# A change to a kernel

A Trainium2 kernel in raw Bass. Each change is traced through the code before it is run; then its result is given, and at the end why.

## The inputs

From the reference program:

~~~python
kernel_name = 'mk_xattn_seq_d2_seqx_r4_15ef7e'
~~~

The reference program's inputs, by name, type and shape:

~~~text
x: float32 [2, 512, 512]
ctx_2048: float32 [2, 1024, 512]
mask_Bx1xSxS2_ff0: float32 [2, 1, 512, 1024]
L0_xattn_Wq: float32 [512, 512]
L0_xattn_bq: float32 [512]
L0_xattn_Wk: float32 [512, 128]
L0_xattn_bk: float32 [128]
L0_xattn_Wv: float32 [512, 128]
L0_xattn_bv: float32 [128]
L0_xattn_Wo: float32 [512, 512]
L0_xattn_bo: float32 [512]
L0_xattn_gamma: float32 [512]
L0_xattn_beta: float32 [512]
L1_xattn_ln1_scale: float32 [512]
L1_xattn_ln1_offset: float32 [512]
L1_xattn_wq1: float32 [512, 2048]
L1_xattn_bq1: float32 [2048]
L1_xattn_wk1: float32 [512, 2048]
L1_xattn_bk1: float32 [2048]
L1_xattn_wv1: float32 [512, 2048]
L1_xattn_bv1: float32 [2048]
L1_xattn_wo1: float32 [2048, 512]
L1_xattn_bo1: float32 [512]
L1_xattn_bias_k1: float32 [1, 1, 16, 128]
L1_xattn_bias_v1: float32 [1, 1, 16, 128]
L1_xattn_ln2_scale: float32 [512]
L1_xattn_ln2_offset: float32 [512]
L1_xattn_wq2: float32 [512, 2048]
L1_xattn_bq2: float32 [2048]
L1_xattn_wk2: float32 [512, 2048]
L1_xattn_bk2: float32 [2048]
L1_xattn_wv2: float32 [512, 2048]
L1_xattn_bv2: float32 [2048]
L1_xattn_wo2: float32 [2048, 512]
L1_xattn_bo2: float32 [512]
L1_xattn_bias_k2: float32 [1, 1, 16, 128]
L1_xattn_bias_v2: float32 [1, 1, 16, 128]
L1_xattn_ln_mlp_scale: float32 [512]
L1_xattn_ln_mlp_offset: float32 [512]
L1_xattn_w_fc1: float32 [512, 2048]
L1_xattn_b_fc1: float32 [2048]
L1_xattn_w_fc2: float32 [2048, 512]
L1_xattn_b_fc2: float32 [512]
~~~

## The kernel

This version passes the check below. Parts that the changes do not touch are left out, as marked.

~~~python
from contextlib import ExitStack
import numpy as np
import concourse.bass as bass
from concourse import mybir
F32 = mybir.dt.float32
F32R = mybir.dt.float32r
BF16 = mybir.dt.bfloat16
F16 = mybir.dt.float16
ALU = mybir.AluOpType
ACT = mybir.ActivationFunctionType
AX = mybir.AxisListType
P = 128
B, L, S, D = 2, 512, 1024, 512
CT, LT, ST = D // P, L // P, S // P
# ... lines 15 to 17 left out
PAIRS = HEADS // 2
F = 2048
FPAIRS = F // 256
SCALE0 = HD ** -0.5
SCALE1 = KD ** -0.5
assert HD == 16
EPS0, EPS1 = 1e-6, 1e-5
Q_ORDER = (0, 0, 1, 1, 0, 2)
K_ORDER = (0, 1, 0, 1, 2, 0)
STACK = HD * len(Q_ORDER)
KVP = KVH // 2
UNIT = 2 * GROUPS
UNITS0 = KVP * LT
STEPS0 = UNITS0 * UNIT
RING = 2 * GROUPS
STEPS = 2 * LT
P_Q = (2, 3, 4, 5)
ROWS_OF_UNIT = (0, 0, 0, 1, 1, 1, 2, 1, 1, 2, 1, 1, 2, 1, 1, 1)
assert sum(ROWS_OF_UNIT) == LAYERS * PAIRS and len(ROWS_OF_UNIT) == UNITS0
U_PROJ0, U_MLP = 6, 2 * FPAIRS
U_B = U_PROJ0 + LT + U_MLP
M_K0, M_K1, M_V, M_START0 = (0, 1), (2, 3), (4, 5), 6
S_Q0, S_Q1, S_V2, S_V3, S_T, M_START = 0, 1, 2, 7, (3, 5, 8, 10), 12
V2, V3, PV0, Q0, K0, OUT0 = 0, 1, 2, 3, (4, 5), (6, 7, 8, 9)
Q1, K1, PV1, OUT1, V, M_PAIR = 10, (11, 13), 12, (14, 15, 16, 17), (18, 19), 20
L_V2, L_V3, L_PV0, L_T0, L_T1, L_OUT0, L_T2, L_T3 = 0, 1, 2, 3, 5, (7, 8, 9, 10), 11, 13
L_K0, L_PV1, L_OUT1, L_K1, L_V, M_LAST = (15, 17), 16, (18, 19, 20, 21), (22, 23), (24, 25), 26
E_V2, E_V3, E_PV0, E_T0, E_T1, E_OUT0, E_T2, E_T3 = 0, 1, 2, 3, 5, (7, 8, 9, 14), 10, 12
E_PV1, E_OUT1, M_END = 15, (16, 17, 18, 19), 20
M_S = [M_START0, M_START0 + M_START - 2 + PAIRS * M_PAIR - M_PAIR + M_LAST]
M_LOOP = [m + M_START - 2 for m in M_S]
M_TAIL = [m + (PAIRS - 1) * M_PAIR for m in M_LOOP]
M_B = M_TAIL[-1] + M_END
RING1 = 4
F_Q0, F_K0, F_Q1, F_K1 = 0, (1, 2), 3, (4, 5)
FS_K0, FS_K1, FS_Q0, FS_Q1 = (0, 1), (2, 3), 4, 5
F_PAIR, V_PAIR = 6, 4
X_LAYER = HEADS - 2
QK_B = 1 + LAYERS * PAIRS + FPAIRS // 2
V_B = LAYERS * PAIRS
VO_B = 2 * LAYERS * PAIRS + FPAIRS
ROWS = 2 + LAYERS
TURNS = 1 + LAYERS
TURN_ORDER = (2, 3, 0, 1)
PASSES = ((0, 0), (0, 1), (1, 0))
def build(nc, d):
    with ExitStack() as ctx:
        sems = {}
# ... lines 66 to 72 stand in the diff
            made = []
            for i in range(n):
                made.append(nc.alloc_sbuf_tensor_at(name if n == 1 else f"{name}{i}", shape, dt, offset=at[0]))
                at[0] += (size + 31) // 32 * 32
            return made[0] if n == 1 else made
        ctxT = sb("ctxT", [P, CT, S], F32R, 2)
        hT = sb("hT", [P, CT, L], F32R, 2)
        aT0 = nc.alloc_sbuf_tensor_at("aT0", [P, KVP, L], F32, offset=at[0] - 2 * CT * L * 4)
        w0o = nc.alloc_sbuf_tensor_at("w0o", [P, KVP, D], F32, offset=at[0] - CT * L * 4)
        bvr = nc.alloc_sbuf_tensor_at("bvr", [LAYERS * PAIRS, 2, 256], F32, offset=at[0])
        x_res = sb("x_res", [P, LT, D], F32)
        row = sb("row", [P, D], F32)
        stg_qk = sb("stg_qk", [P, 2, CT * 256], F32)
        tmp_lo = nc.alloc_sbuf_tensor_at("tmp_lo", [P, 512], F32, offset=at[0])
        stg_vo = sb("stg_vo", [P, 2, D], F32)
        bv_row = sb("bv_row", [P, 256], F32)
        ident = sb("ident", [P, P], F32)
        zero = sb("zero", [P, 1], F32)
        cols = sb("cols", [P, LAYERS * 4 * HEADS], F32)
        lnc = sb("lnc", [P, (LAYERS + 1) * 2 * CT], F32)
        cols0 = sb("cols0", [P, 5], F32)
        cols0q = sb("cols0q", [P, 4], F32)
        ones = sb("ones", [P, P], F32)
        colf = sb("colf", [P, F // P], F32)
        bv0 = sb("bv0", [P, P], F32)
# ... lines 98 to 104 stand in the diff
        mask = sb("mask", [P, LT, S], F32)
        loop0 = at[0]
        sm = sb("sm", [P, S], F32, 2)
        p0 = sb("p0", [P, S], F32, 2)
        pt0 = sb("pt0", [P, ST, P], F32, RING)
        small_at = at[0]
        nm0 = sb("nm0", [P, 2], F32)
        z0 = sb("z0", [P, 2, UNIT], F32)
        rz0 = sb("rz0", [P, 2, UNIT], F32)
        r0 = sb("r0", [P, UNIT, HD], F32, 2)
        rb0 = sb("rb0", [P, P], F32, 2)
        small_end = at[0]
        wob = sb("wob", [P, 2, D], F32, 2)
        acc = sb("acc", [P, LAYERS, D], F32)
        ends = [at[0]]
        at[0] = loop0
        w0q = sb("w0q", [P, CT, D], F32R, 2)
        w0kv = sb("w0kv", [P, CT, 256], F32R, 2)
        inputs_at = at[0] + 4096
        at[0] = inputs_at
        st_ctx = sb("st_ctx", [P, CT, S], F32)
        st_x = sb("st_x", [P, CT, L], F32)
        parts_at = at[0]
        st_kv = sb("st_kv", [P, CT, 256], F32)
        ends.append(at[0])
        at[0] = parts_at
        parts = sb("parts", [P, 3, 512], BF16, 3)
# ... lines 132 to 138 stand in the diff
        projected_at = at[0]
        kT = [sb(f"kT{h}_", [P, S], F32R, 2) for h in range(2)]
        qT = [sb(f"qT{h}_", [P, L], F32R, 2) for h in range(2)]
        v = sb("v", [P, ST, 256], F32R, 2)
        p = sb("p", [P, S], F32, 2)
        turned_at = at[0]
        pT = sb("pT", [P, 4, ST * P], F32R, 2)
        pb = sb("pb", [P, 4, ST * P], F32)
        gb = nc.alloc_sbuf_tensor_at("gb", [P, 2, D], F32, offset=at[0] - 4 * ST * P * 4)
        row1 = sb("row1", [P, D], F32)
        nmx = sb("nmx", [P, STEPS], F32)
        nm = sb("nm", [P, STEPS], F32)
        pext = sb("pext", [P, STEPS], F32)
        sums = sb("sums", [P, STEPS], F32)
        z = sb("z", [P, STEPS], F32)
        r = sb("r", [P, STEPS], F32)
        ends.append(at[0])
        at[0] = turned_at
        h_tok = sb("h_tok", [P, LT, D], F32)
        h_fea = sb("h_fea", [P, CT, L], F32)
        at[0] = projected_at
        g = sb("g", [P, L], F32, 2)
        gT = [[sb(f"gT{k}{i}_", [P, L], F32R, 2) for i in range(2)] for k in range(2)]
        at[0] = max(at[0], loop0)
        wo_even = sb("wo_even", [P, 2, D], F32R, 2)
        assert at[0] <= turned_at
        w2 = (wo_even, wo)
        assert max(ends) <= nc.sbuf_usable_end, (max(ends), nc.sbuf_usable_end)
        ps_s = [ctx.enter_context(nc.psum_tensor(f"ps_s{i}", [P, S], F32)) for i in range(2)]
        ps_t = [ctx.enter_context(nc.psum_tensor(f"ps_t{i}", [P, 512], F32)) for i in range(2)]
        ps_m = [ctx.enter_context(nc.psum_tensor(f"ps_m{i}", [P, 512], F32)) for i in range(2)]
        ring1 = [*ps_t, *ps_m]
        scr_k = nc.dram_tensor("scr_k", [2, P, 3, 512], BF16, kind="Internal").ap()
        scr_bv = nc.dram_tensor("scr_bv", [LAYERS * PAIRS, 256], F32, kind="Internal").ap()
        scr_q = nc.dram_tensor("scr_q", [4, P, 3, 512], BF16, kind="Internal").ap()
        const_in = sem("const_in")
        xres_in, kv_in, ctx_in, x_in = sem("xres_in"), sem("kv_in"), [sem(f"ctx_in{c}") for c in range(CT)], sem("x_in")
        mask_in, mask_rest, row_in, rows0_in = sem("mask_in"), sem("mask_rest"), sem("row_in"), sem("rows0_in")
        qk_in, vo_in, bv_in = sem("qk_in"), sem("vo_in"), sem("bv_in")
        scr_k_out, scr_q_out, stack_in, stack_rest = sem("scr_k_out"), sem("scr_q_out"), sem("stack_in"), sem("stack_rest")
        out_done = sem("out_done")
        const_made, zero_made = sem("const_made"), sem("zero_made")
        in_hi = sem("in_hi")
        kv_lo, ctx_lo, x_lo = sem("kv_lo"), sem("ctx_lo"), sem("x_lo")
        cols_scaled = sem("cols_scaled")
        wide_done = sem("wide_done")
        qk_hi, qk_lo, w0q_hi, w0q_lo = sem("qk_hi"), sem("qk_lo"), sem("w0q_hi"), sem("w0q_lo")
        vo_hi, vo_lo = sem("vo_hi"), sem("vo_lo")
# ... lines 187 to 193 left out
        rz0_done = sem("rz0_done")
        pv0_done, r0_done, rb0_filled, rb0_done = sem("pv0_done"), sem("r0_done"), sem("rb0_filled"), sem("rb0_done")
# ... lines 196 to 250 left out
        def _(sp):
# ... lines 252 to 264 left out
            def load_vo(use, src):
                sp.wait_ge(vo_lo, use + 1)
                sp.dma_start(stg_vo[:], src).then_inc(vo_in, 16)
# ... lines 268 to 281 left out
            def batch(b, last):
# ... lines 283 to 314 left out
                def load_wv(f):
                    load_vo(b * VO_B + 2 * f, d["wv"][f, :, :].rearrange("p (s n) -> p s n", s=2))
# ... lines 317 to 363 left out
                        sp.wait_ge(h_lo, CT * (b + 1) * TURNS)
                        load_kv(b + 1)
                    if fp == FPAIRS - 2 and not last:
                        load_ctx(b + 1, range(CT // 2, CT))
                        load_st_x(b + 1)
                if not last:
                    load_w0q(b + 1)
                for lt in range(LT):
                    sp.wait_ge(out_ready, b * LT + lt + 1)
                    sp.dma_start(d["out"][b, :, lt, :], x_res[:, lt, :]).then_inc(out_done, 16)
                sp.wait_ge(out_done, 16 * LT * (b + 1))
                apart()
            for j in range(4):
                sp.sem_inc(moved_in[j], 16)
            load_kv(0)
            load_ctx(0, range(CT // 2, CT))
            for dst, name in ((cols, "cols"), (cols0, "cols0"), (colf, "colf"), (lnc, "lnc"), (bv0, "bv0"),
                              (bvr, "bv")):
                src = d[name]
                sp.dma_start(dst[:], src.partition_broadcast(P) if name == "bv0" else src).then_inc(const_in, 16)
            load_st_x(0)
            load_w0q(0)
            sp.wait_ge(bv_made, 1)
            sp.dma_start(scr_bv, bvr[:, 0, :]).then_inc(bv_out, 16)
            sp.wait_ge(bv_out, 16)
            apart()
            with sp.Fori(0, B - 1) as b:
                batch(b, False)
            batch(B - 1, True)
        @block.gpsimd
        def _(pool):
            nc.gpsimd.memset(zero[:], 0.0).then_inc(zero_made, 1)
            pool.wait_ge(zero_made, 1)
            nc.gpsimd.memset(ones[:], 1.0)
            nc.gpsimd.memset(ident[:], 0.0).then_inc(const_made, 1)
            pool.wait_ge(const_made, 1)
            nc.gpsimd.affine_select(out=ident[:], in_=ident[:], compare_op=ALU.not_equal, fill=1.0, base=0,
                                    pattern=[[-1, P]], channel_multiplier=1).then_inc(const_made, 1)
            pool.sem_inc(proj_lo, 2)
            pool.sem_inc(qk_lo, 2)
            pool.sem_inc(vo_lo, 1)
            pool.sem_inc(moved_lo, 4)
            pool.sem_inc(row_added, 1)
            def lo(out, x, hi):
                return nc.gpsimd.tensor_tensor(out, x, f32(hi), ALU.subtract)
            def lo_qk(use, slot):
                pool.wait_ge(qk_hi, 2 * use + slot + 1)
                flat = [w[:, slot].rearrange("p c n -> p (c n)") for w in wa]
# ... lines 412 to 419 stand in the diff
            def lo_w0(b, use, w):
                staged = stg_qk[:].rearrange("p s (c n) -> p (s c) n", n=D)
                for i in range(CT):
                    if i == 0:
                        pool.wait_ge(w0q_hi, b + 1)
                    else:
                        pool.wait_ge(qk_hi, 2 * use + 2)
                    n = slice(i * P, (i + 1) * P)
                    lo(w[1][:, :, n], staged[:, :, n], w[0][:, :, n]).then_inc(w0q_lo, 1)
                pool.wait_ge(w0q_lo, CT * (b + 1))
                pool.sem_inc(qk_lo, 2)
            def add_row(of=row):
                nc.gpsimd.tensor_tensor(x_res[:], x_res[:], of[:].unsqueeze(1).to_broadcast([P, LT, D]),
                                        ALU.add).then_inc(row_added, 1)
            def lo_turn(k):
                for i in range(2):
                    pool.wait_ge(h_hi, CT * k + i + 1)
                    c = TURN_ORDER[i]
                    lo(hT[1][:, c, :], h_fea[:, c, :], hT[0][:, c, :]).then_inc(h_lo, 1)
                pool.wait_ge(h_lo, CT * (k + 1))
            def lo_kv(b):
                pool.wait_ge(in_hi, b * (CT + 2) + 1)
                lo(w0kv[1][:], st_kv[:], w0kv[0][:]).then_inc(kv_lo, 1)
            def lo_ctx(b, c):
                pool.wait_ge(in_hi, b * (CT + 2) + 1 + c + 1)
                lo(ctxT[1][:, c, :], st_ctx[:, c, :], ctxT[0][:, c, :]).then_inc(ctx_lo, 1)
            lo_w0(0, 0, w0q)
            def batch(b, last):
                def value_rows(f):
                    y, pr = divmod(f, PAIRS)
                    w, at_bias = wob[f % 2], (4 * y + 3) * HEADS + 2 * pr
                    pool.wait_ge(wob_in[f % 2], 16 * (b * PAIRS + f // 2 + 1))
                    nc.gpsimd.tensor_tensor(w[:], w[:], cols[:, at_bias:at_bias + 2].unsqueeze(2)
                                            .to_broadcast([P, 2, D]), ALU.mult).then_inc(wob_scaled, 1)
                    pool.wait_ge(wob_scaled, b * V_B + f + 1)
                    for s in range(2):
                        nc.gpsimd.tensor_tensor(acc[:, y, :], acc[:, y, :], w[:, s, :], ALU.add).then_inc(acc_done, 1)
                        pool.wait_ge(acc_done, (b * V_B + f) * 2 + s + 1)
                u0 = b * UNITS0
                for u in range(UNITS0):
                    if u == 2:
                        pool.wait_ge(xres_in, 16 * (b + 1))
                        pool.wait_ge(row_in, 16 * (2 * b + 1))
                        add_row()
                        pool.wait_ge(acc_in, 16 * (b + 1))
                        pool.wait_ge(const_in, 16 * 6)
                    for i in range(ROWS_OF_UNIT[u]):
                        value_rows(sum(ROWS_OF_UNIT[:u]) + i)
# ... lines 468 to 473 left out
                for y in range(LAYERS):
                    def lo_proj(k):
                        pool.wait_ge(proj_hi, V0 + k + 1)
                        dst = v_tiles(k)
                        lo(dst[1], proj[k % 2][:].rearrange("p (s n) -> p s n", s=2), dst[0]).then_inc(proj_lo, 1)
                    def lo_moved(x, js):
                        for j in js:
                            pool.wait_ge(moved_hi, 4 * x + j + 1)
                            lo(pT[1][:, j, :], f32(pT[1][:, j, :]), pT[0][:, j, :]).then_inc(moved_lo, 1)
# ... lines 483 to 501 left out
                    def pair(pr, first):
                        f = f0 + pr
                        x = x0 + 2 * pr
                        if not first:
# ... lines 506 to 508 left out
                    def body(pr, first):
                        nonlocal V0
                        f, x = pair(pr, first)
                        if not first:
# ... lines 513 to 528 left out
                        body(pr, False)
                    f, x = pair(PAIRS - 1, False)
                    V0 = (b * V_B + f) * V_PAIR
                    for i in range(2):
                        lo_proj(2 + i)
                    lo_o(b * VO_B + 2 * f + 1)
                    for i in range(2):
                        lo_qk(b * QK_B + 2 + f, i)
                    denominators(b * V_B + f, 1)
                    if y + 1 < LAYERS:
                        lo_v(b * VO_B + 2 * f + 2)
                lo_turn(b * TURNS + 2)
                lo_o(b * VO_B + 2 * V_B, w2[0])
                lo_o(b * VO_B + 2 * V_B + 1, w2[1])
                for fp in range(1, FPAIRS - 1):
                    if fp % 2 == 1:
                        lo_qk(b * QK_B + 2 + V_B + fp // 2, 0)
                    lo_o(b * VO_B + 2 * V_B + fp + 1, w2[(fp + 1) % 2])
                    if fp % 2 == 1:
                        lo_qk(b * QK_B + 2 + V_B + fp // 2, 1)
                    if fp == 2:
                        pool.wait_ge(ln_done, (b * 3 + 3) * LT)
                        pool.wait_ge(row_in, 16 * (2 * b + 2))
                    if 2 <= fp < 2 + LT:
                        lt = fp - 2
                        of_row = nc.gpsimd.tensor_tensor(x_res[:, lt, :], x_res[:, lt, :], row[:], ALU.add)
                    if fp == 1 + LT:
                        of_row.then_inc(row_added, 1)
                    if fp == 5 and not last:
                        lo_kv(b + 1)
                        lo_ctx(b + 1, 0)
                if not last:
                    lo_ctx(b + 1, 1)
                    lo_ctx(b + 1, 2)
                    lo_w0(b + 1, (b + 1) * QK_B, w0q)
            with pool.Fori(0, B - 1) as b:
                batch(b, False)
            batch(B - 1, True)
        @block.scalar
        def _(act):
            def copy(out, in_):
                return nc.scalar.activation(out, in_, ACT.Copy)
            def split_w0(use, w, n):
                act.wait_ge(qk_in, 16 * (use + 1))
                staged = stg_qk[:].rearrange("p s (c n) -> p (s c) n", n=D)
                return copy(w[0][:, :, n], staged[:, :, n])
            def split_qk(use, slot):
                act.wait_ge(qk_in, 16 * (use + 1))
# ... lines 577 to 583 stand in the diff
                copy(w[0][:], stg_vo[:]).then_inc(vo_hi, 1)
            def root(k):
                act.wait_ge(var_done, k + 1)
                nc.scalar.activation(lnv[:, 1, :], lnv[:, 0, :], ACT.Sqrt).then_inc(sqrt_done, 1)
            def turn_hi(k):
                for i, c in enumerate(TURN_ORDER):
                    act.wait_ge(h_done, CT * k + i + 1)
                    copy(hT[0][:, c, :], h_fea[:, c, :]).then_inc(h_hi, 1)
            def hi_kv(b):
                act.wait_ge(kv_in, 16 * (b + 1))
                copy(w0kv[0][:], st_kv[:]).then_inc(in_hi, 1)
            def hi_ctx(b, c):
                act.wait_ge(ctx_in[c], 16 * (b + 1))
                copy(ctxT[0][:, c, :], st_ctx[:, c, :]).then_inc(in_hi, 1)
            def hi_x(b):
                act.wait_ge(x_in, 16 * (b + 1))
                nc.scalar.activation(hT[0][:], st_x[:], ACT.Copy, scale=SCALE0).then_inc(in_hi, 1)
            def wide(b, i):
                act.wait_ge(bank_filled, b * U_B + i + 1)
                if i in (3, 4):
                    act.wait_ge(scr_k_out, 32 * (b + 1))
                if i == 5:
                    act.wait_ge(scr_q_out, 16 * (b * 4 + 1))
                nc.scalar.activation(parts[i % 3][:, 0, :], ps_m[i % 2][:], ACT.Identity, scale=1.0,
                                     bias=column0(i)).then_inc(wide_done, 1)
            hi_kv(0)
            for c in range(CT):
                hi_ctx(0, c)
            hi_x(0)
            def batch(b, last):
                act.wait_ge(kv_lo, b + 1)
                act.wait_ge(cols_scaled, 1)
                act.wait_ge(col_done, LAYERS)
                act.wait_ge(mlp_out, b * FPAIRS + 1)
                split_w0(b * QK_B, w0q, slice(0, P)).then_inc(w0q_hi, 1)
                for i in range(2):
                    wide(b, i)
                split_w0(b * QK_B, w0q, slice(P, D)).then_inc(qk_hi, 2)
                for i in range(2, 6):
                    wide(b, i)
                t0 = b * STEPS0
                def exp0(t):
                    u, i = t // UNIT, t % UNIT
                    if t >= 2:
                        act.wait_ge(t0_filled[1], t0 + t - 1)
                    if t % UNIT == 0 and u >= 2:
                        act.wait_ge(rz0_done, b * UNITS0 + u - 1)
# ... lines 631 to 634 left out
                def copied0(t, q):
# ... lines 636 to 638 left out
                    copy(pt0[t % RING][:, 4 * q:4 * q + 4, :], half0(t, q)[:].rearrange("p (s n) -> p s n", s=4))\
# ... lines 640 to 642 left out
                for t in range(STEPS0):
# ... lines 644 to 646 left out
                    if t % UNIT == GROUPS - 1 and t > UNIT:
                        u = t // UNIT - 1
                        act.wait_ge(rb0_filled, b * UNITS0 + u + 1)
                        copy(rb0[u % 2][:], inverse0(u)).then_inc(rb0_done, 1)
                act.wait_ge(rb0_filled, b * UNITS0 + UNITS0)
                copy(rb0[1][:], inverse0(UNITS0 - 1)).then_inc(rb0_done, 1)
                act.wait_ge(row_added, b * ROWS + 2)
                for y in range(LAYERS):
                    act.wait_ge(row1_filled, LAYERS * b + y + 1)
                    copy(rows1[y][:], ps_t[y][:]).then_inc(row1_made, 1)
                for y in range(LAYERS):
                    def hi_proj(n, k):
                        act.wait_ge(m_free, rt + n + RING1 + 1)
                        copy(v_tiles(k)[0], proj[k % 2][:].rearrange("p (s n) -> p s n", s=2)).then_inc(proj_hi, 1)
# ... lines 661 to 670 left out
                    def exp_moved(t, x):
                        act.wait_ge(pb_done, LT * x + t % LT + 1)
                        exp(t)
                    def turned(n, t):
                        for q in range(2):
                            act.wait_ge(m_filled, rt + n + q + 1)
                            copy(turned_in(pT[0], q, t % LT), turned_from(bank1(n + q))).then_inc(t_hi, 1)
                    def hi_moved(x, js):
                        for j in js:
                            act.wait_ge(moved_in[j], 64 * (x + 1) + 16)
                            copy(pT[0][:, j, :], f32(pT[1][:, j, :])).then_inc(moved_hi, 1)
# ... lines 682 to 684 left out
                    def hi_c(n):
                        act.wait_ge(proj_lo, V0 + V_PAIR + 2)
                        act.wait_ge(m_filled, rt + n + 1)
                        copy(cT[0][:], bank1(n)[:]).then_inc(c_hi, 1)
# ... lines 689 to 709 left out
                    v01 = M_V if y == 0 else [M_TAIL[0] + n for n in L_V]
                    hi_proj(v01[0], 0)
                    hi_column(s0 + S_Q0, 0, 0, q_all(0))
                    hi_column(s0 + S_Q1, 0, 1, q_all(1))
                    hi_proj(v01[1], 1)
                    exp(0)
                    exp(1)
                    hi_proj(s0 + S_V2, 2)
                    turned(s0 + S_T[0], 0)
                    turned(s0 + S_T[1], 1)
                    exp(2)
                    exp(3)
                    extra_weights(0)
                    hi_proj(s0 + S_V3, 3)
                    turned(s0 + S_T[2], 2)
                    turned(s0 + S_T[3], 3)
                    exp(4)
                    split_qk(b * QK_B + 2 + f0, 0)
                    exp(5)
                    split_qk(b * QK_B + 2 + f0, 1)
                    def body(pr, first):
                        nonlocal T, V0, rt, at_cols
                        f, x = f0 + pr, x0 + 2 * pr
                        it = b * V_B + f
                        T, V0 = it * STEPS, it * V_PAIR
                        rt = b * M_B + pr * M_PAIR
                        n = M_LOOP[y]
                        at_cols = y * 4 * HEADS + pr * 2 + 2
                        if not first:
                            hi_moved(x - 1, (3,))
                            exp_moved(4, x)
                            hi_proj(n + V2, 2)
                            exp_moved(5, x)
                            hi_proj(n + V3, 3)
                        else:
                            hi_c(n + PV0)
                        exp_moved(6, x)
                        if not first:
                            split_qk(b * QK_B + 2 + f, 0)
                            split_qk(b * QK_B + 2 + f, 1)
                        exp_moved(7, x)
                        extra_weights(1)
                        split_o(b * VO_B + 2 * f + 1)
                        if not first:
                            hi_c(n + PV0)
                        hi_column(n + Q0, 0, 0, q_all(0))
                        hi_column(n + K0[0], 1, 0, k_half(0, 0))
# ... lines 757 to 768 stand in the diff
                        hi_c(n + PV1)
                        exp_moved(11, x + 1)
                        extra_weights(0)
                        hi_column(n + K1[1], 1, 1, k_half(1, 1))
                        hi_moved(x + 1, (0, 1))
                        hi_proj(n + V[0], 0)
                        hi_moved(x + 1, (2,))
                        hi_proj(n + V[1], 1)
                    body(0, True)
                    with act.Fori(1, PAIRS - 1) as pr:
                        body(pr, False)
                    f, x = f0 + PAIRS - 1, x0 + X_LAYER
                    it = b * V_B + f
                    T, V0, rt = it * STEPS, it * V_PAIR, b * M_B
                    n = M_TAIL[y]
                    more = y + 1 < LAYERS
                    at_cols = (y + 1) * 4 * HEADS
                    hi_moved(x - 1, (3,))
                    exp_moved(4, x)
                    hi_proj(n + L_V2, 2)
                    exp_moved(5, x)
                    hi_proj(n + L_V3, 3)
                    split_o(b * VO_B + 2 * f + 1)
                    for i in range(2):
                        split_qk(b * QK_B + 2 + f, i)
                    hi_c(n + (L_PV0 if more else E_PV0))
                    turned(n + (L_T0 if more else E_T0), 4)
                    exp(6)
                    turned(n + (L_T1 if more else E_T1), 5)
                    exp(7)
                    extra_weights(1)
                    if more:
                        split_v(b * VO_B + 2 * f + 2)
                    turned(n + (L_T2 if more else E_T2), 6)
                    turned(n + (L_T3 if more else E_T3), 7)
                    if more:
                        hi_column(n + L_K0[0], 1, 0, k_half(0, 0))
                    hi_c(n + (L_PV1 if more else E_PV1))
                    if more:
                        hi_column(n + L_K0[1], 1, 0, k_half(0, 1))
                root(b * ROWS + 3)
                turn_hi(b * 3 + 2)
                split_o(b * VO_B + 2 * V_B, w2[0])
                def gelu(fp):
                    act.wait_ge(g_lo, (b * FPAIRS + fp) * 2 + 2)
                    for i in range(2):
                        act.wait_ge(bank_filled, b * U_B + U_B - U_MLP + 2 * fp + i + 1)
                        nc.scalar.activation(g[i][:], ps_m[i][:], ACT.Gelu,
                                             bias=colf[:, fp * 2 + i:fp * 2 + i + 1]).then_inc(bank_free, 1)
                    for i in range(2):
                        act.wait_ge(bank_free, b * U_B + U_B - U_MLP + 2 * fp + i + 3)
                        copy(gT[fp % 2][i][0][:], g[i][:]).then_inc(g_hi, 1)
# ... lines 821 to 844 left out
        def _(pe):
# ... lines 846 to 879 left out
            with pe.Fori(0, B) as b:
# ... lines 881 to 972 left out
                        pe.wait_ge(r0_done, u0 + u + 1)
                        nc.tensor.transpose(inverse0(u), r0[u % 2][:].rearrange("p h d -> p (h d)"),
                                            ident[:]).then_inc(rb0_filled, 1)
                for t in range(3):
                    scores0(t)
                turned0(0)
                scores0(3)
                for t in range(1, STEPS0):
                    turned0(t)
                    if t + 3 == STEPS0 // KVP:
                        pe.wait_ge(stack_rest, 16 * 30 * (b + 1))
                    if t + 3 < STEPS0:
                        scores0(t + 3)
                    if t >= GROUPS and t % 2 == 1:
                        for i in (t % GROUPS - 1, t % GROUPS):
                            values0(t // GROUPS * GROUPS - GROUPS, i)
                for i in range(4):
                    values0(STEPS0 - GROUPS, i)
                pe.wait_ge(acc_done, (b + 1) * V_B * 2)
                for y in range(LAYERS):
                    nc.tensor.matmul(ps_t[y][:], ones[:], acc[:, y, :], start=True, stop=True)\
                        .then_inc(row1_filled, 1)
                n0 = nb + U_PROJ0
                pe.wait_ge(w0o_in, 16 * (b + 1))
                for lt in range(LT):
                    pe.wait_ge(a0_done, u0 + UNITS0 - 1 + (lt > 0))
                    free(n0 + lt)
                    for c in range(KVP):
                        mm = nc.tensor.matmul(ps_m[(lt + 1) % 2][:], aT0[:, c, lt * P:(lt + 1) * P], w0o[:, c, :],
                                              start=c == 0, stop=c == KVP - 1)
                    mm.then_inc(bank_filled, 1)
                for y in range(LAYERS):
                    def free1(n):
                        pe.wait_ge(m_free, rt + n + 1)
                    def freed(n):
                        pe.wait_ge(m_free, rt + n + RING1 + 1)
                    def project(n, slot, h, src, tokens):
                        free1(n)
                        passes(bank1(n)[:], lambda x, c: wa[x][:, slot, c, h * P:(h + 1) * P],
                               lambda q, c: src[q][:, c, tokens], CT).then_inc(m_filled, 1)
                    def project_k(n, h, i):
                        project(n, 1, h, ctxT, slice(i * 512, (i + 1) * 512))
                    def project_q(n, h):
                        project(n, 0, h, hT, slice(0, L))
                    def project_v(n, i, halves=(0, 1)):
                        if halves[0] == 0:
                            free1(n)
                        for s in halves:
# ... lines 1021 to 1027 stand in the diff
                        h, lt = t // LT % 2, t % LT
                        if t >= 2:
                            pe.wait_ge(exp_done, T + t - 1)
                        for n in range(2):
                            mm = passes(ps_s[t % 2][:, n * 512:(n + 1) * 512],
                                        lambda x, c: qT[h][x][:, lt * P:(lt + 1) * P],
                                        lambda q, c: kT[h][q][:, n * 512:(n + 1) * 512], 1)
                        mm.then_inc(s_filled, 1)
                    def turned(n, t):
                        pe.wait_ge(exp_done, T + t + 1)
                        for q in range(2):
                            free1(n + q)
                            for s in range(4):
                                st = 4 * q + s
                                mm = nc.tensor.transpose(bank1(n + q)[:, s * P:(s + 1) * P],
                                                         p[t % 2][:, st * P:(st + 1) * P], ident[:])
                            mm.then_inc(m_filled, 1)
                    def values(n, h, x=None):
                        free1(n)
                        out = bank1(n)[:].rearrange("p (t j n) -> p t j n", t=LT, j=4)
                        for st in range(ST):
                            if st % 2 == 0:
                                if h == 0:
                                    pe.wait_ge(proj_lo, V0 + st // 2 + 3)
                                if x is not None and st == 0:
                                    pe.wait_ge(moved_lo, 4 * x + 8)
                            for i, (a, c) in enumerate(PASSES):
                                mm = nc.tensor.matmul(out, v[a][:, st, h * P:(h + 1) * P],
                                                      pT[c][:, :, st * P:(st + 1) * P]
                                                      .rearrange("p j (t n) -> p t j n", t=LT),
                                                      start=st == 0 and i == 0, stop=st == ST - 1 and i == 2)
                        mm.then_inc(m_filled, 1)
                    def output(ns, h, of, lts):
                        freed(of)
                        for n, lt in zip(ns, lts):
                            free1(n)
                            passes(bank1(n)[:], lambda x, c: cT[x][:, lt * P:(lt + 1) * P],
                                   lambda q, c: wo[q][:, h, :], 1).then_inc(m_filled, 1)
                    f0 = y * PAIRS
                    it = b * V_B + f0
                    x0, h0 = (b * LAYERS + y) * X_LAYER, (b * LAYERS + y) * HEADS
                    T, V0, rt = it * STEPS, it * V_PAIR, b * M_B
                    s0 = M_S[y]
                    if y == 0:
                        pe.wait_ge(qk_lo, 2 * (b * QK_B + 1) + 4)
                        pe.wait_ge(row1_made, LAYERS * (b + 1))
                        for i in range(2):
                            project_k(M_K0[i], 0, i)
# ... lines 1076 to 1078 left out
                        pe.wait_ge(vo_lo, b * VO_B + 2)
# ... lines 1080 to 1088 left out
                    for mm in normed([bank1(s0 + S_Q0)[:], bank1(s0 + S_Q1)[:]],
                                     [lambda x, c, h=h: wa[x][:, 0, c, h * P:(h + 1) * P] for h in range(2)],
# ... lines 1091 to 1106 left out
                    def body(pr, first):
# ... lines 1108 to 1112 left out
                        if first:
# ... lines 1114 to 1123 left out
                        if not first:
# ... lines 1125 to 1130 left out
                        pe.wait_ge(vo_lo, b * VO_B + 2 * f + 3)
# ... lines 1132 to 1142 left out
                        pe.wait_ge(vo_lo, b * VO_B + 2 * f + 4)
# ... lines 1144 to 1165 left out
                    pe.wait_ge(vo_lo, b * VO_B + 2 * f + 3)
# ... lines 1167 to 1180 left out
                    if more:
                        for i in range(2):
                            project_k(n + L_K1[i], 1, i)
                        pe.wait_ge(vo_lo, b * VO_B + 2 * f + 4)
# ... lines 1185 to 1188 left out
                def hidden(fp):
# ... lines 1190 to 1193 left out
                    ws = [lambda x, c, i=i: wa[x][:, slot, c, i * P:(i + 1) * P] for i in range(2)]
# ... lines 1195 to 1200 left out
                def product(fp):
                    pe.wait_ge(vo_lo, b * VO_B + 2 * V_B + fp + 2)
# ... lines 1203 to 1216 left out
        def _(dve):
# ... lines 1218 to 1234 left out
            def lo_x(b):
                dve.wait_ge(in_hi, (b + 1) * (CT + 2))
                flat = [t.rearrange("p c n -> p (c n)") for t in (hT[1][:], st_x[:], f32(hT[0][:]))]
                nc.vector.scalar_tensor_tensor(out=flat[0], in0=flat[1], scalar=SCALE0, in1=flat[2],
# ... lines 1239 to 1296 left out
            def batch(b, last):
# ... lines 1298 to 1382 left out
                for y in range(LAYERS):
# ... lines 1384 to 1396 left out
                    def maxima(t):
                        i = t % STEPS
                        dve.wait_ge(s_filled, T + t + 1)
                        nc.vector.tensor_reduce(nmx[:, i:i + 1], ps_s[t % 2][:], AX.X, ALU.max, negate=True)\
                            .then_inc(raw_done, 1)
                        dve.wait_ge(raw_done, T + t + 1)
                        nc.vector.tensor_scalar(nm[:, i:i + 1], nmx[:, i:i + 1], 0.0, SCALE1,
                                                ALU.min, ALU.mult).then_inc(nm_done, 1)
# ... lines 1405 to 1463 left out
                    dve.wait_ge(bv_in, 16 * (it + 1))
                    for i in range(2):
                        add_bv(v01[i], i)
                    lo_column(s0 + S_Q0, FS_Q0, 0, 0, q_all(0))
                    lo_column(s0 + S_Q1, FS_Q1, 0, 1, q_all(1))
                    maxima(0)
                    maxima(1)
                    add_bv(s0 + S_V2, 2)
                    maxima(2)
                    turned(s0 + S_T[0], 0, 0)
                    maxima(3)
                    turned(s0 + S_T[1], 1, 0)
                    add_bv(s0 + S_V3, 3)
                    turned(s0 + S_T[2], 2, 0)
                    turned(s0 + S_T[3], 3, 0)
                    maxima(4)
                    blocks(4, x0)
                    maxima(5)
                    blocks(5, x0)
                    dve.wait_ge(row_added, b * ROWS + 3 + y)
                    apart()
                    def body(pr, first):
                        nonlocal it, F0, T, V0, rt, at_cols
                        f, x = f0 + pr, x0 + 2 * pr
                        it = b * V_B + f
                        F0, T, V0, rt = (it + 1) * F_PAIR, it * STEPS, it * V_PAIR, b * M_B + pr * M_PAIR
                        n = M_LOOP[y]
                        at_cols = y * 4 * HEADS + pr * 2 + 2
                        if first:
                            denominators(0)
                            lo_c(n + PV0, 2 * pr)
                        else:
                            maxima(4)
                            add_bv(n + V2, 2)
                            maxima(5)
                            blocks(4, x)
                            add_bv(n + V3, 3)
                            blocks(5, x)
                        maxima(6)
                        maxima(7)
                        blocks(6, x)
                        blocks(7, x)
                        if not first:
                            denominators(0)
                            lo_c(n + PV0, 2 * pr)
                        lo_column(n + Q0, F_Q0, 0, 0, q_all(0))
                        lo_column(n + K0[0], F_K0[0], 1, 0, k_half(0, 0))
# ... lines 1511 to 1518 stand in the diff
                        maxima(10)
                        blocks(10, x + 1)
                        maxima(11)
                        denominators(1)
                        lo_c(n + PV1, 2 * pr + 1)
                        blocks(11, x + 1)
                        lo_column(n + K1[1], F_K1[1], 1, 1, k_half(1, 1))
                        output([n + o for o in OUT1], 1, range(LT))
                        V0 = (it + 1) * V_PAIR
                        dve.wait_ge(bv_in, 16 * (it + 2))
                        add_bv(n + V[0], 0)
                        add_bv(n + V[1], 1)
                    body(0, True)
                    with dve.Fori(1, PAIRS - 1) as pr:
                        body(pr, False)
                    it = b * V_B + f0 + PAIRS - 1
                    F0, T, V0, rt = (it + 1) * F_PAIR, it * STEPS, it * V_PAIR, b * M_B
                    n = M_TAIL[y]
                    more = y + 1 < LAYERS
                    out0, out1 = ([n + o for o in (L_OUT0 if more else E_OUT0)],
                                  [n + o for o in (L_OUT1 if more else E_OUT1)])
                    at_cols = (y + 1) * 4 * HEADS
                    maxima(4)
                    add_bv(n + L_V2, 2)
                    maxima(5)
                    add_bv(n + L_V3, 3)
                    maxima(6)
                    maxima(7)
                    denominators(0)
                    lo_c(n + (L_PV0 if more else E_PV0), HEADS - 2)
                    turned(n + (L_T0 if more else E_T0), 4, LT * 2)
                    turned(n + (L_T1 if more else E_T1), 5, LT * 2)
                    lts = LT if more else LT - 1
                    output(out0[:lts], 0, range(lts))
                    turned(n + (L_T2 if more else E_T2), 6, LT * 2)
                    turned(n + (L_T3 if more else E_T3), 7, LT * 2)
                    if more:
                        lo_column(n + L_K0[0], FS_K0[0], 1, 0, k_half(0, 0))
                    else:
                        output(out0[lts:], 0, range(lts, LT))
                    denominators(1)
                    lo_c(n + (L_PV1 if more else E_PV1), HEADS - 1)
                    if more:
                        lo_column(n + L_K0[1], FS_K0[1], 1, 0, k_half(0, 1))
                    summed(lambda lt: output(out1[lt:lt + 1], 1, [lt]), m_free, rt + out1[0] + RING1)
                norm(b * ROWS + 3, EPS1)
                tokens_normal()
# ... lines 1566 to 1588 left out
def laid_out(inputs):
# ... lines 1590 to 1606 left out
    qkv = np.stack([np.stack([tiles(w).reshape(P, CT, PAIRS, 256).transpose(2, 0, 1, 3) for w in ws], axis=2)
                    for ws in zip(both("wq"), both("wk"), both("wv"))]).reshape(LAYERS * PAIRS, P, 3, CT * 256)
    w1 = tiles(i["L1_xattn_w_fc1"]).reshape(P, CT, FPAIRS // 2, 2, 256).transpose(2, 0, 3, 1, 4)
    d["wqk"] = np.concatenate([qkv[:, :, 0:2], w1.reshape(FPAIRS // 2, P, 2, CT * 256)])
    d["wv"] = qkv[:, :, 2]
# ... lines 1612 to 1635 left out
~~~

## The check

Each version is built for the chip and then run in the instruction-level simulator with its race detector on. The run must end, and the outputs must be finite and agree with the reference within bounds. A version can fail by a data race, a semaphore race, a deadlock, NaN or inf, wrong values, a read of memory that it has not written, or a refusal by the build. The simulator fills memory that was never written with NaN and refuses most reads of bytes that still belong to an earlier tile.

## Change 1, to the kernel above

~~~diff
--- before.py
+++ after.py
@@ -66,7 +66,7 @@
         def sem(name):
             sems[name] = ctx.enter_context(nc.semaphore(name))
             return sems[name]
-        start = (nc.sbuf_base + 31) // 32 * 32
+        start = (nc.sbuf_base + 127) // 128 * 128
         at = [start]
         def sb(name, shape, dt, n=1):
             size = int(np.prod(shape[1:])) * (2 if dt in (BF16, F16) else 4)
@@ -98,7 +98,9 @@
         stats = sb("stats", [P, LT, 6], F32)
         mean_var = sb("mean_var", [P, LT, 2], F32)
         lnv = sb("lnv", [P, 5, LT], F32)
+        at[0] = (at[0] + 127) // 128 * 128
         region = at[0]
+        at[0] += 128
         q_stack = sb("q_stack", [STACK, NH0, L], BF16)
         k_stack = sb("k_stack", [STACK, KVH, S], BF16)
         v32 = sb("v32", [P, ST, KVH, 2 * HD], F32)
@@ -132,7 +134,10 @@
         assert parts_at >= small_end
         ends.append(at[0])
         at[0] = region
-        wa = sb("wa", [P, 3, CT, 256], F32R, 2)
+        wa = sb("wa", [P, 2, CT, 256], F32R, 2)
+        at[0] += 32
+        wv = sb("wv", [P, CT, 256], F32R, 2)
+        at[0] += 96
         wo = sb("wo", [P, 2, D], F32R, 2)
         proj = sb("proj", [P, 512], F32, 2)
         cT = [nc.alloc_sbuf_tensor_at(f"cT{i}", [P, L], F32R, offset=at[0] - (2 - i) * 2048) for i in range(2)]
@@ -412,8 +417,8 @@
                 lo(flat[1], stg_qk[:, slot, :], flat[0]).then_inc(qk_lo, 1)
             def lo_v(use):
                 pool.wait_ge(vo_hi, use + 1)
-                flat = wa[1][:, 2].rearrange("p c n -> p (c n)"), wa[0][:, 2].rearrange("p c n -> p (c n)")
-                lo(flat[0], stg_vo[:].rearrange("p s n -> p (s n)"), flat[1]).then_inc(vo_lo, 1)
+                flat = [w[:].rearrange("p c n -> p (c n)") for w in wv]
+                lo(flat[1], stg_vo[:].rearrange("p s n -> p (s n)"), flat[0]).then_inc(vo_lo, 1)
             def lo_o(use, w=wo):
                 pool.wait_ge(vo_hi, use + 1)
                 lo(w[1][:], stg_vo[:], w[0][:]).then_inc(vo_lo, 1)
@@ -577,7 +582,7 @@
                 copy(wa[0][:, slot].rearrange("p c n -> p (c n)"), stg_qk[:, slot, :]).then_inc(qk_hi, 1)
             def split_v(use):
                 act.wait_ge(vo_in, 16 * (use + 1))
-                copy(wa[0][:, 2].rearrange("p c n -> p (c n)"), stg_vo[:].rearrange("p s n -> p (s n)"))\
+                copy(wv[0][:].rearrange("p c n -> p (c n)"), stg_vo[:].rearrange("p s n -> p (s n)"))\
                     .then_inc(vo_hi, 1)
             def split_o(use, w=wo):
                 act.wait_ge(vo_in, 16 * (use + 1))
@@ -757,12 +762,14 @@
                         if not first:
                             hi_moved(x, (0,))
                         hi_column(n + K0[1], 1, 0, k_half(0, 1))
-                        hi_moved(x, (0, 1, 2) if first else (1, 2, 3))
+                        hi_moved(x, (0, 1) if first else (1, 2, 3))
                         exp_moved(8, x + 1)
                         hi_column(n + Q1, 0, 1, q_all(1))
                         if first:
+                            hi_moved(x, (2,))
+                        exp_moved(9, x + 1)
+                        if first:
                             hi_moved(x, (3,))
-                        exp_moved(9, x + 1)
                         split_v(b * VO_B + 2 * f + 2)
                         hi_column(n + K1[0], 1, 1, k_half(1, 0))
                         exp_moved(10, x + 1)
@@ -1021,7 +1028,7 @@
                             st = 2 * i + s
                             mm = passes(bank1(n)[:, s * 256:(s + 1) * 256],
                                         lambda x, c: ctxT[x][:, c, st * P:(st + 1) * P],
-                                        lambda q, c: wa[q][:, 2, c, :], CT)
+                                        lambda q, c: wv[q][:, c, :], CT)
                         if halves[-1] == 1:
                             mm.then_inc(m_filled, 1)
                     def scores(t):
@@ -1511,8 +1518,8 @@
                         lo_column(n + K0[1], F_K0[1], 1, 0, k_half(0, 1))
                         output([n + o for o in OUT0], 0, range(LT))
                         maxima(8)
+                        maxima(9)
                         lo_column(n + Q1, F_Q1, 0, 1, q_all(1))
-                        maxima(9)
                         blocks(8, x + 1)
                         lo_column(n + K1[0], F_K1[0], 1, 1, k_half(1, 0))
                         blocks(9, x + 1)
~~~

### Trace

**Step 1. Inventory, in diff order.**
- `start` is rounded to 128 instead of 32.
- `at[0]` is rounded to 128 before `region`, then `at[0] += 128` moves `q_stack` and all that follows it.
- `wa` loses its third slot. 32 bytes of padding, a new pair `wv`, and 96 bytes of padding precede `wo`.
- `lo_v` (Pool) writes `wv[1]` from `stg_vo` and `wv[0]`; its semaphores stay `vo_hi`, `vo_lo`.
- `split_v` (Activation) writes `wv[0]`.
- Activation body, first trip only: `hi_moved` of j=2 moves behind `hi_column(n + Q1...)`, and j=3 moves behind `exp_moved(9, x + 1)`.
- `project_v` (PE) reads `wv[q][:, c, :]`.
- DVE body: `maxima(9)` moves before `lo_column(n + Q1...)`.

**Step 2. Constants.** `UNITS0 = KVP * LT` = 16 with LT=4 gives KVP=4 and KVH=8. `ROWS_OF_UNIT` sums to 16. With two layers (`M_S` has two entries), PAIRS=8 and HEADS=16. Taking NH0*HD = D with HD=16, NH0=32 and GROUPS=4.

**Step 3. Relative layout.** `q_stack` is 32·512·2 = 32768 B, `k_stack` 16384, `v32` 8192 and `mask` 16384. Thus `loop0` is `q_stack`+73728, as before. Relative to `q_stack`, `wa0` is -128..8064, `wa1` 8064..16256, `wv0` 16288..20384 and `wv1` 20384..24480. The 96 bytes bring `wo` to 24576. Before, two `wa` of 12288 B also ended at 24576. Everything from `wo` on, and everything from `loop0` on, keeps its mutual overlaps, so the asserts on `turned_at` and `parts_at` compare the same differences. The first 128 bytes of `wa0` overlap only the new gap.

**Step 4. Bytes in total.** From `start` to `lnv`:
- `ctxT` 32768, `hT` 16384, `x_res` 8192, `row` 2048
- `stg_qk` 8192, `stg_vo` 4096, `bv_row` 1024, `ident` 512
- `zero` 32, `cols` 512, `lnc` 96, `cols0` and `cols0q` 64
- `ones` 512, `colf` 64, `bv0` 512, `stats` 96, `mean_var` 32, `lnv` 96

The sum is 75232. It rounds to 75264, and `q_stack` starts at 75392.

First end: 73728 + `sm` 8192 + `p0` 8192 + `pt0` 32768 + small tensors 2208 + `wob` 8192 + `acc` 4096 = 137376. The attention end is 24576 + `wo` 8192 + `proj` 4096 + `kT` 16384 + `qT` 8192 + `v` 16384 + `p` 8192 + `pT` 32768 + `pb` 16384 + `row1` 2048 + six of 32 = 137408. The largest end is therefore `start` + 212800, against `start` + 212640 before.

Does it fit? The Trainium skill's SBUF page puts the usable size at about 208 KiB, which is 212992. That leaves under 200 bytes, less whatever `start` takes beyond the DMA scratch. `nc.sbuf_base` is not printed. This stays a real but unproved risk.

**Step 5. Do the moved weights land on live `q_stack` bytes?** `wa` and `wv` lie wholly inside the old span apart from the gap. The printed Activation code passes `act.wait_ge(row1_filled, LAYERS * b + y + 1)` before the layer loop that writes weights. PE issues that matmul after its last `scores0`. The TensorE page says matmuls complete in program order, so all reads of `q_stack` are over. Lines 631 to 646 are left out and no split is visible there. Which byte of `q_stack` a weight covers thus makes no difference. For batch b+1 the stack can be reloaded only after new projections, and PE issues those after the hidden layer's reads of `wa`. The `wv` reads are older still.

**Step 6. Is every `wv` byte written before it is read?** `split_v` covers all 1024 elements of `wv[0]` from `stg_vo` [P,2,512]. `lo_v` waits `vo_hi` at `use + 1` and writes `wv[1]`. PE waits `vo_lo` (first `b * VO_B + 2`, later `+ 2 * f + 4`) and reads [P,256] slices of F32R, the dtype used before. In `lo_v`, `flat[1]` is the low tile and `flat[0]` the high one, so `lo(out, x, hi)` has its operands in the right order. All are SBUF operands, legal for Pool. Increments and waits keep their numbers.

**Step 7. Does the DVE swap starve anything?** `maxima(9)` waits `s_filled` T+10. `scores(9)` waits `exp_done` at T+8, which is exp(7), issued earlier on Activation. The swap could hang only if PE needed bank Q1=10 freed before `scores(9)`. In the ring of four, bank 10 is next needed by 14, `OUT1[0]`. That product needs `hi_c(n + PV1)`, which Activation issues after `exp_moved(10, x + 1)`, so PE must have issued scores 9 and 10 first. Steps 8 to 11 use head 0 (`t // LT % 2`), hence `qT[0]` and not the Q1 column. Banks 11, 12 and 13 need 7, 8 and 9, freed by `output([n + o for o in OUT0]...)` ahead of both. `nm[:, 1:2]` was last read by `extra_weights(0)`, issued ahead of exp(7), long done. `raw_done` and `nm_done` keep their order.

**Step 8. Does the later `hi_moved` hang the first trip?** The order is now j=0,1; exp 8; Q1; j=2; exp 9; j=3; `split_v`. `moved_hi` still rises in order of j, so Pool's `moved_hi >= 4 * x + j + 1` keeps its meaning. The PE reader is `values` with `moved_lo >= 4 * x + 8`, all four parts, for PV1=12. A cycle would need PE to issue PV1 before `scores(9)`, as exp 9 now precedes j=3. The bank numbers put Q1=10 and K1[0]=11 before PV1, and Activation serves exp 9, K1[0] and exp 10 before `hi_c(n + PV1)`. That order suggests `scores(9)` comes first; lines 1132 to 1165, which would settle it, are left out.

**Step 9. Does Pool block on j=2 something that Q1 needs?** Q1 uses `wa` slot 0, split before `body(0, True)` by the two `split_qk` calls. OUT0, ahead of Q1, needs the `lo_o` of `2 * f + 1`. The printed tail puts `lo_o` early. The body's placement is in left-out lines 513 to 528. `split_v` still follows j=3, so an `lo_v` after `lo_moved` can proceed.

**Step 10. Overwrites of `pb` and `pT`.** `blocks(8, x + 1)` still follows `maxima(9)`. `hi_moved` still waits `moved_in[j]` at `64 * (x + 1) + 16` before reading `pT[1]`, and the next move into it is guarded by counts that are unchanged. A later copy delays those counts and cannot let a writer pass.

**Step 11. Weighing.** No fault is established. The riskiest new access is `wv`, closed by `row1_filled` against the old `q_stack` and by `vo_lo` against PE. What remains is the margin of under 200 bytes, and a possible hang in the first trip's hidden order. The forecast is that the version passes.

Verdict before the run: it passes the check (chance of passing: 80 in 100).

### Result

The version passed the check. It also gave the right result on a Trainium2 chip.

## Why change 1 passed

A near version failed with a data race:

~~~text
RaceCondition: Single-core race (core 0)
WRITE(gb_135) without proper synchronization with prior op READ(z0_91) which is DVE instruction #452, but this WRITE is only synchronized with DVE instructions through #451. The current op is SDMA packets on HWDGE queue of SP (qSPDynamicHW) engines 0,1,2,3,4,5,6,7,8,9,10,11,12,13,14,15 (#93 on engine 0).
Prior Instruction I-13909 : DVE Reciprocal wait:S[r0_done]>=14 out=[dt.float32@rz0_92_set+8:[[16, 128], [1, 8]]] in=[dt.float32@z0_91_set+8:[[16, 128], [1, 8]]]  update:S[rz0_done]++1
[cut]
~~~

From that version to this one:

~~~diff
--- before.py
+++ after.py
@@ -101,4 +101,5 @@
         at[0] = (at[0] + 127) // 128 * 128
         region = at[0]
+        at[0] += 128
         q_stack = sb("q_stack", [STACK, NH0, L], BF16)
         k_stack = sb("k_stack", [STACK, KVH, S], BF16)
~~~

The place most easily broken is where `gb` meets the small attention-0 tiles. Counted from `q_stack`, `pt0` ends and `nm0` begins at 73728 + 8192 + 8192 + 32768 = 122880. `z0` occupies 122912 to 122976.

The new `wa`, the 32 bytes, `wv` and the 96 bytes take 24704 bytes from `region`, against 24576 for the old `wa` pair. The line `at[0] += 128` after `region = at[0]` puts `q_stack` 128 bytes above `region`, so `wo` again starts at `q_stack` + 24576. `gb`, at the start of `pb`, then spans 118784 to 122880: exactly the last `pt0` tile, ending where `nm0` starts. The kernel before the change had the same fit.

Without that line `gb` spans 118912 to 123008 and covers `nm0`, all of `z0` and 32 bytes of `rz0`. The near version's message names this pair: the SP queue's write of `gb` is ordered with DVE only through #451, while the Reciprocal reading `z0` is #452. The shift does not add a wait; it removes the shared bytes.

The deciding rule, from the message, is that a DMA write must be ordered after every earlier read of the same bytes. The overlap comes from the code's offsets. The wait before the `gb` load is not printed.

The trace in hindsight. The forecast was right. Step 3 decided it: `wo` back at 24576 from `q_stack`, with all overlaps from there on kept, is the fact that saves `gb`. The step never named `gb`, `nm0` or `z0`, and step 11 called `wv` the riskiest access, so the tightest border was covered only in general. The totals recount: 75232, 75392, 137376, 137408, 212800. The result settles step 4's doubt, since the build accepted the size, and the hang doubts of steps 8 and 9, since the check and the chip run both ended correctly. Those two steps, and part of step 5, rested on left-out lines.

To carry over. When padding or a split buffer changes the length of one overlay, recompute where each later tile ends against the tiles of the other overlay; here 128 bytes carried `gb` into `z0`, whose last read its load did not wait for.
